# Selective-scan pipeline: decay factors kept in an SBUF ring, shorter drive ring, earlier PE replication, moved convolution staging, merged first statistics

A Trainium2 kernel in raw Bass, reviewed for correctness before it was run.

## The reference

~~~python
import numpy as np
import jax
import jax.numpy as jnp
def _softmax(x, axis=-1):
    return jax.nn.softmax(x, axis=axis)
def _gelu(x):
    return jax.nn.gelu(x, approximate=True)
def _silu(x):
    return jax.nn.silu(x)
def _sigmoid(x):
    return jax.nn.sigmoid(x)
def _layernorm(x, axis=-1, eps=1e-05):
    m = jnp.mean(x, axis=axis, keepdims=True)
    v = jnp.var(x, axis=axis, keepdims=True)
    return (x - m) / jnp.sqrt(v + eps)
def _scatter_add(tgt, idx, src, axis=0):
    return tgt.at[idx].add(src)
def _segment_sum(src, seg, n):
    return jax.ops.segment_sum(src, seg, n)
kernel_name = 'mk_prb_d1_jaxref_r8_6d6c79'
def setup_inputs(seed: int=0):
    np.random.seed(seed)
    _w = jnp.asarray
    def _L0_attn_setup():
        import jax, jax.numpy as jnp
        import numpy as np
        EMBED = 128
        DSTATE = 16
        DCONV = 4
        DTRANK = 64
        B = 2
        T = 256
        key = jax.random.key(seed)
        ks = jax.random.split(key, 8)
        def w(k, shape, s=0.02):
            return jax.random.normal(k, shape, dtype=jnp.float32) * s
        return dict(x=jax.random.normal(ks[0], (B, T, EMBED), dtype=jnp.float32), in_proj_w=w(ks[1], (2 * EMBED, EMBED)), in_proj_b=jnp.zeros((2 * EMBED,), jnp.float32), conv_w=w(ks[2], (EMBED, 1, DCONV)), conv_b=jnp.zeros((EMBED,), jnp.float32), x_proj_w=w(ks[3], (DTRANK + 2 * DSTATE, EMBED)), x_proj_b=jnp.zeros((DTRANK + 2 * DSTATE,), jnp.float32), dt_proj_w=w(ks[4], (EMBED, DTRANK)), dt_proj_b=jnp.zeros((EMBED,), jnp.float32), A_log=jnp.log(jnp.arange(1, DSTATE + 1, dtype=jnp.float32))[None, :], D_param=jnp.ones((EMBED,), jnp.float32), out_proj_w=w(ks[5], (EMBED, EMBED)), out_proj_b=jnp.zeros((EMBED,), jnp.float32), skip_proj_w=w(ks[6], (EMBED, EMBED)), skip_proj_b=jnp.zeros((EMBED,), jnp.float32))
    _L0_attn_in = _L0_attn_setup()
    def _L0_ffn_setup():
        import jax, jax.numpy as jnp
        import numpy as np
        B, T, D, F, E = (2, 128, 128, 512, 8)
        EPS = 1e-06
        key = jax.random.key(seed)
        k = jax.random.split(key, 5)
        scale = 0.02
        return {'x': jax.random.normal(k[0], (B, T, D), dtype=jnp.float32), 'rms_w': jnp.ones((D,), dtype=jnp.float32), 'gate_w': jax.random.normal(k[1], (E, D), dtype=jnp.float32) * scale, 'W1': jax.random.normal(k[2], (E, D, F), dtype=jnp.float32) * scale, 'b1': jnp.zeros((E, F), dtype=jnp.float32), 'W2': jax.random.normal(k[3], (E, F, D), dtype=jnp.float32) * scale, 'b2': jnp.zeros((E, D), dtype=jnp.float32)}
    _L0_ffn_in = _L0_ffn_setup()
    _d = {'L0_attn_x': _L0_attn_in['x'], 'L0_attn_in_proj_w': _L0_attn_in['in_proj_w'], 'L0_attn_in_proj_b': _L0_attn_in['in_proj_b'], 'L0_attn_conv_w': _L0_attn_in['conv_w'], 'L0_attn_conv_b': _L0_attn_in['conv_b'], 'L0_attn_x_proj_w': _L0_attn_in['x_proj_w'], 'L0_attn_x_proj_b': _L0_attn_in['x_proj_b'], 'L0_attn_dt_proj_w': _L0_attn_in['dt_proj_w'], 'L0_attn_dt_proj_b': _L0_attn_in['dt_proj_b'], 'L0_attn_A_log': _L0_attn_in['A_log'], 'L0_attn_D_param': _L0_attn_in['D_param'], 'L0_attn_out_proj_w': _L0_attn_in['out_proj_w'], 'L0_attn_out_proj_b': _L0_attn_in['out_proj_b'], 'L0_attn_skip_proj_w': _L0_attn_in['skip_proj_w'], 'L0_attn_skip_proj_b': _L0_attn_in['skip_proj_b'], 'L0_ffn_rms_w': _L0_ffn_in['rms_w'], 'L0_ffn_gate_w': _L0_ffn_in['gate_w'], 'L0_ffn_W1': _L0_ffn_in['W1'], 'L0_ffn_b1': _L0_ffn_in['b1'], 'L0_ffn_W2': _L0_ffn_in['W2'], 'L0_ffn_b2': _L0_ffn_in['b2']}
    _x0 = _d['L0_attn_x']
    _d['L0_attn_x'] = jax.random.normal(jax.random.fold_in(jax.random.key(seed), 1), (4, 1024, 128), dtype=_x0.dtype)
    del _x0
    return _d
def reference(L0_attn_x, L0_attn_in_proj_w, L0_attn_in_proj_b, L0_attn_conv_w, L0_attn_conv_b, L0_attn_x_proj_w, L0_attn_x_proj_b, L0_attn_dt_proj_w, L0_attn_dt_proj_b, L0_attn_A_log, L0_attn_D_param, L0_attn_out_proj_w, L0_attn_out_proj_b, L0_attn_skip_proj_w, L0_attn_skip_proj_b, L0_ffn_rms_w, L0_ffn_gate_w, L0_ffn_W1, L0_ffn_b1, L0_ffn_W2, L0_ffn_b2):
    def _L0_attn_ref(x, in_proj_w, in_proj_b, conv_w, conv_b, x_proj_w, x_proj_b, dt_proj_w, dt_proj_b, A_log, D_param, out_proj_w, out_proj_b, skip_proj_w, skip_proj_b):
        import jax, jax.numpy as jnp
        import numpy as np
        EMBED = 128
        DSTATE = 16
        DCONV = 4
        DTRANK = 64
        B = 2
        T = 256
        Bsz, Tlen, Dm = x.shape
        xr = x @ in_proj_w.T + in_proj_b
        x_in, res = jnp.split(xr, 2, axis=-1)
        xc = jax.lax.conv_general_dilated(x_in.transpose(0, 2, 1), conv_w, (1,), [(DCONV - 1, 0)], dimension_numbers=('NCH', 'OIH', 'NCH'), feature_group_count=Dm)
        xc = (xc + conv_b[None, :, None]).transpose(0, 2, 1)
        xc = jax.nn.silu(xc)
        ssm = xc @ x_proj_w.T + x_proj_b
        delta, Bp, Cp = jnp.split(ssm, [DTRANK, DTRANK + DSTATE], axis=-1)
        delta = jax.nn.softplus(delta @ dt_proj_w.T + dt_proj_b)
        A = -jnp.exp(A_log)
        dA = jnp.exp(delta[..., None] * A)
        dBu = delta[..., None] * Bp[:, :, None, :] * xc[..., None]
        def op(l, r):
            Ai, Bi = l
            Aj, Bj = r
            return (Aj * Ai, Bj + Aj * Bi)
        _, ys = jax.lax.associative_scan(op, (dA, dBu), axis=1)
        y = (ys * Cp[:, :, None, :]).sum(-1)
        y = y + xc * D_param
        y = y * jax.nn.silu(res)
        return y @ out_proj_w.T + out_proj_b + (x @ skip_proj_w.T + skip_proj_b)
    def _L0_ffn_ref(x, rms_w, gate_w, W1, b1, W2, b2):
        import jax, jax.numpy as jnp
        import numpy as np
        B, T, D, F, E = (2, 128, 128, 512, 8)
        EPS = 1e-06
        ms = jnp.mean(x * x, axis=-1, keepdims=True)
        xn = x * jax.lax.rsqrt(ms + EPS) * rms_w
        logits = jnp.einsum('btd,ed->bte', xn, gate_w)
        scores = jax.nn.softmax(logits, axis=-1)
        top1_idx = jnp.argmax(scores, axis=-1)
        top1_score = jnp.max(scores, axis=-1)
        out = jnp.zeros_like(xn)
        for e in range(E):
            h = jax.nn.silu(jnp.einsum('btd,df->btf', xn, W1[e]) + b1[e])
            ye = jnp.einsum('btf,fd->btd', h, W2[e]) + b2[e]
            out = jnp.where((top1_idx == e)[..., None], ye, out)
        return out * top1_score[..., None]
    x = L0_attn_x
    xn = _layernorm(x, axis=-1)
    x = x + _L0_attn_ref(xn, L0_attn_in_proj_w, L0_attn_in_proj_b, L0_attn_conv_w, L0_attn_conv_b, L0_attn_x_proj_w, L0_attn_x_proj_b, L0_attn_dt_proj_w, L0_attn_dt_proj_b, L0_attn_A_log, L0_attn_D_param, L0_attn_out_proj_w, L0_attn_out_proj_b, L0_attn_skip_proj_w, L0_attn_skip_proj_b) + _L0_ffn_ref(xn, L0_ffn_rms_w, L0_ffn_gate_w, L0_ffn_W1, L0_ffn_b1, L0_ffn_W2, L0_ffn_b2)
    return x
_drawn_inputs = setup_inputs
def setup_inputs(seed=0):
    import zlib
    import numpy as np
    out = dict(_drawn_inputs(seed))
    spreads = {'L0_attn_in_proj_b': (0.0, 0.8),
     'L0_attn_conv_b': (0.0, 0.8),
     'L0_attn_x_proj_b': (0.0, 0.8),
     'L0_attn_dt_proj_b': (0.0, 0.8),
     'L0_attn_D_param': (1.0, 0.6),
     'L0_attn_out_proj_b': (0.0, 0.8),
     'L0_attn_skip_proj_b': (0.0, 0.8),
     'L0_ffn_rms_w': (1.0, 0.6),
     'L0_ffn_b1': (0.0, 2.0),
     'L0_ffn_b2': (0.0, 2.0)}
    factors = {'L0_attn_in_proj_w': 8.0,
     'L0_attn_conv_w': 8.0,
     'L0_attn_x_proj_w': 8.0,
     'L0_attn_dt_proj_w': 8.0,
     'L0_attn_A_log': 8.0,
     'L0_attn_out_proj_w': 8.0,
     'L0_ffn_gate_w': 3.093,
     'L0_ffn_W1': 6.078,
     'L0_ffn_W2': 5.604,
     'L0_attn_skip_proj_w': 5.654}
    for name, (base, spread) in spreads.items():
        noise = np.random.default_rng([zlib.crc32(name.encode()), seed]).standard_normal(out[name].shape)
        drawn = base * np.exp(spread * noise) if base else spread * noise
        out[name] = jnp.asarray(drawn.astype(out[name].dtype))
    for name, factor in factors.items():
        out[name] = (out[name] * factor).astype(out[name].dtype)
    return out
~~~

## The kernel before

This version passed the check below.

Parts that the change does not touch are left out, as marked.

~~~python
from contextlib import ExitStack
import concourse.bass as bass
from concourse import mybir
F32 = mybir.dt.float32
BF16 = mybir.dt.bfloat16
I32 = mybir.dt.int32
ALU = mybir.AluOpType
ACT = mybir.ActivationFunctionType
AX_X = mybir.AxisListType.X
P = 128
B, T, D = 4, 1024, 128
N = 16
K = 4
R = 64
E, F = 8, 512
L = 512
HALVES = T // L
CH = B * HALVES
BPC = L // P
NB = CH * BPC
EC = P // N
UNITS = D // EC
UB = UNITS * HALVES
QUADS = 4
FC = F // P
TILES = NB + E - 1
TPB = TILES // (B - 1)
assert TPB * (B - 1) == TILES
LN_EPS, RMS_EPS = 1e-5, 1e-6
SOFTPLUS_CUT = 30.0
ROOT_MAGIC = float(0x5F3759DF)
RING_B, RING_P = 4, 8
GAT = 4 * F // P
AHEAD = 2
HEAD = 4
assert HEAD <= UNITS
DVE_P = {15, 31}
DVE_P_LAST = {15, 31, 14, 30, 5, 7, 9, 11, 13, 17, 19, 21, 23, 25, 27, 29}
assert all(w >= HEAD for w in DVE_P | DVE_P_LAST)
SLOT_HIDDEN = (4, 6, 8, 10, 12, 14, 17, 20, 22, 24, 26, 29, 32)
SLOT_DOWN = (7, 9, 11, 13, 15, 19, 21, 23, 25, 27, 30, 33, 35)
SLOT_TURN = (HEAD,) + SLOT_HIDDEN[:-1]
SLOT_GATE = SLOT_HIDDEN[1:] + (34,)
assert len(SLOT_HIDDEN) == len(SLOT_DOWN) == TPB and max(SLOT_DOWN) < UB + HEAD
def tiles_at(slots, b, w, first_one, last):
    if w < HEAD:
        return [] if first_one else [(b - 1, i) for i in range(TPB) if slots[i] == w + UB]
    return [] if last else [(b, i) for i in range(TPB) if slots[i] == w]
SLOT_HI, SLOT_REST, SLOT_MID, SLOT_LO, SLOT_STORE, SLOT_STACK = 0, 1, 3, 4, 6, 8
SLOT_B, SLOT_C = (4, 5), (5, 9)
SLOTS_SUM = (6, 10, 14)
SLOT_SUM_LAST, SLOT_PROJECT = 0, 2
def batches(engine, slot):
    for w in range(HEAD):
        slot(0, w, True, False)
    with engine.Fori(0, B - 1) as b:
        for w in range(HEAD, UB):
            slot(b, w, False, False)
        for w in range(HEAD):
            slot(b + 1, w, False, False)
    for w in range(HEAD, UB):
        slot(B - 1, w, False, True)
FIRST_GATHER, EXTRA_GATHER, GATHER_LAG = 6, 17, 3
def gathers(w):
    def until(v):
        return min(NB, sum(1 + (x in DVE_P_LAST and x >= EXTRA_GATHER) for x in range(FIRST_GATHER, v)))
    return list(range(until(w), until(w + 1)))
def combines(w):
    def until(v):
        return min(NB, sum(len(gathers(x)) for x in range(0, v - GATHER_LAG)))
    return list(range(until(w), until(w + 1)))
def before(units, w):
    return sum(1 for x in units if x < w)
def block_program(nc, x, w_in, w_x, w_dt, w_out, w_skip, w_gate, w_exp, b1b2, cols, out_b2,
                  ident_in, strict_in, sel_in, blocksel_in, red_in, first_in, tile_in, out):
    pool_units = [w for w in range(UB) if w not in DVE_P]
    pool_last = [w for w in range(UB) if w not in DVE_P_LAST]
    NP, ND = len(pool_units), len(DVE_P)
    with ExitStack() as ctx:
        def sb(name, shape, dt=F32):
            return ctx.enter_context(nc.sbuf_tensor(name, shape, dt))
        def sem(name):
            return ctx.enter_context(nc.semaphore(name))
        acc = sb("acc", [P, NB, D])
        dd = sb("dd", [P, CH, 2, L])
        xc = sb("xc", [P, CH, L])
        sres = sb("sres", [P, CH, L])
        hst = sb("hst", [P, UNITS, L])
        xr = hst[:, UNITS // 2:UNITS, :].rearrange("p u (j d) -> p (u j) d", d=D)
        dbu = sb("dbu", [P, RING_B, L])
        ch_ = sb("ch", [P, RING_P, L])
        brep = sb("brep", [P, HALVES, L])
        crep = sb("crep", [P, HALVES, L])
        parts = sb("parts", [P, 3, 2 * L], BF16)
        rest = sb("rest", [P, 2 * L])
        stack = sb("stack", [P, HALVES, 4, 2, L], BF16)
        y1 = sb("y1", [P, L])
        yg = sb("yg", [P, L])
        wst = sb("wst", [P, 2, 2 * F])
        b1st = sb("b1st", [3 * FC, 2, P], BF16)
        b2st = sb("b2st", [3, 2, D], BF16)
        blocksel = sb("blocksel", [3 * FC, F], BF16)
        xs = sb("xs", [P, 2, D])
        xsT = sb("xsT", [P, P])
        th = sb("th", [P, F])
        hid = sb("hid", [P, 2, F])
        ysb = sb("ysb", [P, 2, D])
        xin = [dbu[:, 0:2, :].rearrange("p a l -> p (a l)")[:, 0:L + K - 1],
               dbu[:, 2:4, :].rearrange("p a l -> p (a l)")[:, 0:L + K - 1]]
        xn = xr
        conv = [ch_[:, i, :] for i in range(2)]
        low = [ch_[0:R, 2 + i, :] for i in range(2)]
        gat = wst[:, :, :].rearrange("p s (j d) -> p (s j) d", d=D)
        ident = sb("ident", [P, P])
        strict = sb("strict", [P, P])
        ones = sb("ones", [P, P])
        sel = sb("sel", [P, P], BF16)
        red = sb("red", [P, 4, 32])
        win = sb("win", [P, 2 * D])
        wx = sb("wx", [P, R + 2 * P])
        wdt = sb("wdt", [R, D])
        wout = sb("wout", [P, D])
        wsg = sb("wsg", [P, D + E])
        col = sb("col", [P, 10 + K])
        lowb, rms, cw = col[0:R, 8:9], col[:, 9:10], col[:, 10:10 + K]
        ob = sb("ob", [2, D])
        bias_rep = sb("bias_rep", [P, D])
        nega = sb("nega", [P, 2])
        onesb = sb("onesb", [3, P], BF16)
        bb = wst[0:E, :, :].rearrange("p s f -> p (s f)")[:, 0:3 * (F + D)].rearrange("p (k f) -> p k f", k=3)
# ... lines 131 to 133 left out
        sm = sb("sm", [P, 12, NB])
        rt = hst[:, 2:5, :].rearrange("p u l -> p (u l)").rearrange("p (k e j) -> p k e j", k=6, e=E)
        first = sb("first", [P, E, NB])
        cnt = sb("cnt", [P, 6, E])
# ... lines 138 to 146 left out
        bank = [ctx.enter_context(nc.psum_tensor(f"bank{i}", [P, 512], F32)) for i in range(8)]
        bank_d, bank_u, bank_y, bank_h, bank_m, bank_f = bank[0:2], bank[2:4], bank[4], bank[5], bank[6], bank[7]
        rows_in = nc.dram_tensor("rows_in", [TILES * P, D], F32, kind="Internal").ap()
        rows_out = nc.dram_tensor("rows_out", [TILES * P, D], F32, kind="Internal").ap()
        bias_parts = nc.dram_tensor("bias_parts", [E, 3, F + D], BF16, kind="Internal").ap()
        part_rows = nc.dram_tensor("part_rows", [D, 3, 2, L], BF16, kind="Internal").ap()
# ... lines 153 to 164 left out
        parts_stored = sem("parts_stored")
        stack_in = sem("stack_in")
        out_stored = sem("out_stored")
        const_made = sem("const_made")
# ... lines 169 to 211 left out
        repu = sem("repu")
        exped = sem("exped")
        mulb = sem("mulb")
        scanned = sem("scanned")
        pool_p = sem("pool_p")
        dve_p = sem("dve_p")
        reduced = sem("reduced")
        y1_made = sem("y1_made")
        yg_made = sem("yg_made")
# ... lines 221 to 226 left out
        brep_mm = sem("brep_mm")
        brep_ready = sem("brep_ready")
        crep_mm = sem("crep_mm")
        crep_ready = sem("crep_ready")
        xs_turned = sem("xs_turned")
        xs_copied = sem("xs_copied")
        hidden = sem("hidden")
        tanh_made = sem("tanh_made")
        gated = sem("gated")
        down = sem("down")
        ys_copied = sem("ys_copied")
        combined = sem("combined")
        GATE_CONSTS = [(ident, ident_in), (wsg[:, D:], w_gate), (col, cols)]
        PROJ_CONSTS = [(win, w_in), (wsg[:, 0:D], w_skip), (ob, out_b2)]
        CONSTS = [(bb[:, 0, :], b1b2), (wx, w_x), (wdt, w_dt), (wout, w_out), (strict, strict_in), (rest[:, 0:P], sel_in),
                  (rest[0:3 * FC, P:P + F], blocksel_in),
                  (red, red_in), (first, first_in), (tilec, tile_in)]
        x_blocks = x.rearrange("b (n p) d -> p (b n) d", p=P)
        out_blocks = out.rearrange("b (n p) d -> p (b n) d", p=P)
        BANKS, GROUPS, SLOTS = 2, 2, 2
        CREDITS = [(scanned, BANKS), (mulb, BANKS), (reduced, GROUPS), (down, SLOTS), (hidden, SLOTS), (xs_turned, SLOTS),
                   (gated, 1), (acc_added, 2),
                   (y1_made, 1), (ys_copied, 1), (pool_p, NP), (dve_p, ND), (ys_stored[0], 16), (ys_stored[1], 16)]
        def dd_of(c):
            if isinstance(c, int):
                return dd[:, c, :, :].rearrange("p w t -> p (w t)")
            return dd[:, bass.ds(c, 1), :, :].rearrange("p a w t -> p (a w t)")
        def row_of(tile, c):
            if isinstance(c, int):
                return tile[:, c, :]
            return tile[:, bass.ds(c, 1), :].rearrange("p a t -> p (a t)")
        def skip_banks(c):
            return (4, 7) if c % 2 else (2, 3)
        def blocks_of(c):
            if isinstance(c, int):
                return acc[:, BPC * c:BPC * c + BPC, :]
            return acc[:, bass.ds(c * BPC, BPC), :]
        block = ctx.enter_context(nc.Block())
        @block.sync
        def _(sp):
            for credited, n in CREDITS:
                sp.sem_inc(credited, n)
            for c in range(CH):
# ... lines 270 to 293 left out
            def load_stack(c, h):
                sp.wait_ge(parts_stored, 16 * (c + 1))
                for q in range(QUADS):
                    rows = part_rows[32 * q:32 * q + 32].rearrange("(m e) k w t -> (e k) m (w t)", m=4)
                    sp.dma_start(stack[32 * q:32 * q + 3 * EC, h, :, :, :].rearrange("p m w t -> p m (w t)"),
                                 rows).then_inc(stack_in, 16)
            store_parts(0)
            load_stack(0, 0)
# ... lines 302 to 305 left out
            def load_rows(b, i):
                t, s = b * TPB + i, i % 2
                sp.wait_ge(xs_turned, t + (1 if i else 2))
                sp.dma_start(xs[:, s, :], rows_in[bass.ds(t * P, P), :]).then_inc(tile_x_in[s], 16)
            def of_expert(b, i):
# ... lines 311 to 313 left out
            def load_w1(b, i):
                t, s = b * TPB + i, i % 2
                of_expert(b, i)
                sp.wait_ge(hidden, t + (1 if i else 2))
                sp.dma_start(wst[:, s, 0:F], weights[i][:, 0:F]).then_inc(tile_w1_in[s], 16)
                sp.dma_start(b1st[:, s, :], biases[i][:, 0:F].rearrange("k (f p) -> k f p", p=P)).then_inc(tile_w1_in[s], 16)
            def load_w2(b, i):
                t, s = b * TPB + i, i % 2
                if i == 0:
                    of_expert(b, i)
                sp.wait_ge(down, t + (1 if i else 2))
                sp.dma_start(wst[:, s, F:], weights[i][:, F:]).then_inc(tile_w2_in[s], 16)
                sp.dma_start(b2st[:, s, :], biases[i][:, F:]).then_inc(tile_w2_in[s], 16)
# ... lines 327 to 330 left out
            def store_late_rows(b):
                for i in range(TPB):
                    if SLOT_DOWN[i] + 1 >= UB:
                        store_rows(b, i)
            def start(b):
# ... lines 336 to 338 left out
            def batch(b, last):
                for w in range(UB):
                    h, u = divmod(w, UNITS)
                    if not last:
                        for i in range(TPB):
                            if w == SLOT_HIDDEN[i] - 3 and i:
                                load_w1(b, i)
                                if i + 1 < TPB:
                                    load_rows(b, i + 1)
                            if w == min(SLOT_DOWN[i] - 3, UB - 1):
                                load_w2(b, i)
                            if w == SLOT_DOWN[i] + 1:
                                store_rows(b, i)
                    if not (last and h == HALVES - 1):
                        if u == SLOT_STORE:
                            store_parts(b * HALVES + h + 1)
                        if u == SLOT_STACK:
                            load_stack(b * HALVES + h + 1, (h + 1) % 2)
            start(0)
            with sp.Fori(0, B - 2) as b:
# ... lines 359 to 371 left out
        def _(pool):
# ... lines 373 to 408 left out
            def slot(b, w, first_one, last):
                h, u = divmod(w, UNITS)
                c = b * HALVES + h
                more = not (last and h == HALVES - 1)
                if u == SLOT_REST and more:
                    split_rest(c + 1)
                if u == SLOT_LO and more:
                    split_lo(c + 1)
                if w in (pool_last if last else pool_units):
                    pool.wait_ge(scanned, b * UB + w + 1 + BANKS)
                    pool.wait_ge(crep_ready, c + 1)
                    pool.wait_ge(reduced, 4 * c + u // 4 - 1 + GROUPS)
                    pool.tensor_tensor(ch_[:, u % RING_P, :], hst[:, u, :], crep[:, h, :], ALU.mult).then_inc(pool_p, 1)
                if last:
                    if w == FIRST_GATHER:
# ... lines 424 to 433 left out
        def _(act):
# ... lines 435 to 437 left out
            def tap(c):
                act.wait_ge(inx_made, c + 1)
                if c >= 2:
                    act.wait_ge(conv_step, 3 * (c - 1))
                    act.wait_ge(pad_made, 1 + c // 2)
                act.activation(xin[c % 2][:, K - 1:], bank[5][:, :], ACT.Identity, bias=col[:, 0:1]).then_inc(xin_copied, 1)
                act.wait_ge(xin_copied, c + 1)
                if c >= 2:
                    act.wait_ge(xc_made, c - 1)
                act.activation(conv[c % 2], xin[c % 2][:, K - 1:], ACT.Identity, bias=col[:, 2:3],
                               scale=cw[:, K - 1:K]).then_inc(tap_made, 1)
            def gate(c):
                act.wait_ge(inres_made, c + 1)
# ... lines 451 to 460 left out
            def exponential(c):
                act.wait_ge(z_made, c + 1)
                act.activation(dd[:, c, 0, :], dd[:, c, 0, :], ACT.Exp).then_inc(e_made, 1)
            def logarithm(c):
                act.wait_ge(e_made, c + 1)
# ... lines 466 to 474 left out
            def brep_copy(c, h):
                act.wait_ge(brep_mm, c + 1)
                if not (isinstance(c, int) and c == 0):
                    act.wait_ge(mulb, UNITS * (c - 1) + 1 + BANKS)
                act.activation(brep[:, h, :], bank_f[:, :], ACT.Identity, bias=col[:, 6:7]).then_inc(brep_ready, 1)
            def crep_copy(c, h):
                act.wait_ge(crep_mm, c + 1)
                if not (isinstance(c, int) and c == 0):
                    act.wait_ge(reduced, 4 * (c - 1) + GROUPS)
                act.activation(crep[:, h, :], bank_f[:, :], ACT.Identity, bias=col[:, 7:8]).then_inc(crep_ready, 1)
            turned(0)
# ... lines 486 to 495 left out
            act.wait_ge(route, 3)
            act.activation(rt[:, 1], rt[:, 0], ACT.Exp).then_inc(rexp_made, 1)
            act.activation(nega[:, 0:1], col[:, 5:6], ACT.Exp).then_inc(expa_made, 1)
            act.wait_ge(consts_in, 16 * len(CONSTS))
            act.activation(sel[:, :], rest[:, 0:P], ACT.Copy).then_inc(sel_made, 1)
# ... lines 501 to 514 left out
                    before_softplus(c - 5)
                convolved(c - 1)
            before_softplus(CH - 5)
            convolved(CH - 1)
            before_softplus(CH - 4)
            exponential(1)
            exponential(2)
            for c in range(CH - 3, CH):
                before_softplus(c)
                exponential(c - 2)
            exponential(CH - 2)
            exponential(CH - 1)
            for c in range(1, CH):
                logarithm(c)
            brep_copy(0, 0)
            act.wait_ge(bias_stored, 16)
            crep_copy(0, 0)
            act.wait_ge(nega_made, 1)
            def decay(b, w):
                act.wait_ge(repd, b * UB + w + 1)
                act.activation(bank_d[w % 2][:, :], bank_d[w % 2][:, :], ACT.Exp, scale=nega[:, 1:2]).then_inc(exped, 1)
            decay(0, 0)
            decay(0, 1)
            def gain(b, i):
                act.wait_ge(xs_turned, b * TPB + i + 1 + SLOTS)
                act.activation(xsT[:, :], bank_m[:, 0:P], ACT.Copy, scale=rms).then_inc(xs_copied, 1)
            def half_tanh(b, i):
                t = b * TPB + i
                act.wait_ge(hidden, t + 1 + SLOTS)
                act.wait_ge(gated, t + 1)
                act.activation(th[:, :], bank_h[:, :], ACT.Tanh, scale=0.5).then_inc(tanh_made, 1)
            def copy_rows(b, i):
                t, s = b * TPB + i, i % 2
                act.wait_ge(down, t + 1 + SLOTS)
                act.wait_ge(ys_stored[s], 16 * (b * ((TPB + 1 - s) // 2) + i // 2 + 1))
                act.activation(ysb[:, s, :], bank_m[:, P:2 * P], ACT.Copy).then_inc(ys_copied, 1)
            def slot(b, w, first_one, last):
                h, u = divmod(w, UNITS)
                c = b * HALVES + h
                more = not (last and h == HALVES - 1)
                hn = (h + 1) % 2
                if w + AHEAD < UB:
                    decay(b, w + AHEAD)
                elif not last:
                    decay(b + 1, w + AHEAD - UB)
                turns = tiles_at(SLOT_TURN, b, w, first_one, last)
                for tile in turns[:1] if w == HEAD else []:
# ... lines 562 to 578 left out
        def _(dve):
            steps = [0]
            def stat(ins):
                steps[0] += 1
                ins.then_inc(small, 1)
                dve.wait_ge(small, steps[0])
            dve.memset(xin[0][:, 0:K - 1], 0.0).then_inc(pad_made, 1)
            def inverse_root(value, result, tmp):
                stat(dve.tensor_scalar(result.bitcast(I32), value.bitcast(I32), 1, None, ALU.logical_shift_right))
                stat(dve.tensor_scalar(result.bitcast(I32), result.bitcast(I32), -1.0, ROOT_MAGIC, ALU.mult, ALU.add))
                for _ in range(3):
                    stat(dve.tensor_tensor(tmp, result, result, ALU.mult))
                    stat(dve.scalar_tensor_tensor(out=tmp, in0=tmp, scalar=-0.5, in1=value, op0=ALU.mult, op1=ALU.mult))
                    stat(dve.scalar_tensor_tensor(out=result, in0=tmp, scalar=1.5, in1=result, op0=ALU.add, op1=ALU.mult))
            def statistics(lo, hi):
                blocks = slice(BPC * lo, BPC * hi)
                for j in range(BPC * lo, BPC * hi):
# ... lines 596 to 609 left out
            def convolve(c):
                if c % 2:
                    dve.wait_ge(xin_copied, c)
                    dve.tensor_copy(xin[1][:, 0:K - 1], xin[0][:, L:L + K - 1]).then_inc(pad_made, 1)
                    dve.wait_ge(pad_made, 2 + c // 2)
                dve.wait_ge(tap_made, c + 1)
                for n, k in enumerate(range(K - 2, -1, -1)):
                    if n:
                        dve.wait_ge(conv_step, 3 * c + n)
                    dve.scalar_tensor_tensor(out=conv[c % 2], in0=xin[c % 2][:, k:k + L], scalar=cw[:, k:k + 1],
                                             in1=conv[c % 2], op0=ALU.mult, op1=ALU.add).then_inc(conv_step, 1)
            def add_skip_projection(c):
                dve.wait_ge(skip_made, c + 1)
                dve.wait_ge(bias_added, c + 1)
                for i, n in enumerate(skip_banks(c)):
                    o = BPC * c + 2 * i
                    both = bank[n][:, 0:2 * (D + E)].rearrange("p (j d) -> p j d", d=D + E)
                    dve.tensor_copy(logits[:, o:o + 2, :], both[:, :, D:]).then_inc(gate_made, 1)
                    dve.tensor_tensor(acc[:, o:o + 2, :], acc[:, o:o + 2, :], both[:, :, 0:D], ALU.add).then_inc(skip_added, 1)
            def low_copy(c):
                dve.wait_ge(low_made, c + 1)
                if c >= 2:
                    dve.wait_ge(dt_made, c - 1)
                dve.tensor_scalar(low[c % 2], bank[2 + c % 2][0:R, :], lowb, None, ALU.add).then_inc(low_copied, 1)
            def cut(c):
                dve.wait_ge(x_made, c + 1)
                dve.tensor_scalar(dd[:, c, 0, :], dd[:, c, 1, :], SOFTPLUS_CUT, None, ALU.min).then_inc(z_made, 1)
            def delta(c):
                dve.wait_ge(l_made, c + 1)
                dve.tensor_tensor(dd[:, c, 0, :], dd[:, c, 0, :], dd[:, c, 1, :], ALU.max).then_inc(delta_made, 1)
            def delta_u(c):
                dve.wait_ge(delta_made, c + 1)
                dve.tensor_tensor(dd[:, c, 1, :], dd[:, c, 0, :], xc[:, c, :], ALU.mult).then_inc(du_made, 1)
            statistics(0, 1)
            normalise(0)
            statistics(1, 2)
            normalise(1)
            dve.wait_ge(gate_in, 16 * len(GATE_CONSTS))
            dve.tensor_scalar(wsg[:, D:], wsg[:, D:], rms, None, ALU.mult).then_inc(gatew_made, 1)
            statistics(2, CH)
            for c in range(2, CH):
                normalise(c)
                if c >= 3:
                    add_skip_projection(c - 3)
            stat(dve.tensor_tensor(sm[:, 8, :], mv[:, :, 1], sm[:, 4, :], ALU.mult))
            stat(dve.tensor_tensor(sm[:, 8, :], sm[:, 8, :], sm[:, 4, :], ALU.mult))
            stat(dve.tensor_scalar(sm[:, 5, :], sm[:, 8, :], RMS_EPS, None, ALU.add))
            inverse_root(sm[:, 5, :], sm[:, 9, :], sm[:, 3, :])
            dve.tensor_copy(sm[:, 7, 0:1], sm[:, 9, 0:1]).then_inc(rms_ready, 1)
            convolve(0)
            add_skip_projection(CH - 3)
            convolve(1)
            add_skip_projection(CH - 2)
            add_skip_projection(CH - 1)
            done = [0]
            def step(ins):
# ... lines 666 to 698 left out
            dve.wait_ge(expa_made, 1)
            dve.tensor_scalar(nega[:, 1:2], nega[:, 0:1], -1.0, None, ALU.mult).then_inc(nega_made, 1)
            dve.wait_ge(rank_made, 1)
            within = bank[7][:, 0:E * NB].rearrange("p (e j) -> p e j", e=E)
# ... lines 703 to 723 left out
                low_copy(c - 2)
                if c > 4:
                    cut(c - 4)
            for c in range(CH - 2, CH):
                low_copy(c)
                cut(c - 2)
            cut(CH - 2)
            cut(CH - 1)
            for c in range(1, CH):
                delta(c)
                if c > 1:
                    delta_u(c - 1)
            delta_u(CH - 1)
            def drive(b, w):
                h, u = divmod(w, UNITS)
                dve.wait_ge(repu, b * UB + w + 1)
                dve.wait_ge(brep_ready, b * HALVES + h + 1)
                dve.tensor_tensor(dbu[:, w % RING_B, :], bank_u[w % 2][:, :], brep[:, h, :], ALU.mult).then_inc(mulb, 1)
            def scan(b, w, last):
                h, u = divmod(w, UNITS)
                dve.wait_ge(exped, b * UB + w + 1)
                dve.wait_ge(mulb, b * UB + w + 1 + BANKS)
                v, units_p, units_d = (w - UNITS, pool_last, DVE_P_LAST) if last and w >= UNITS else (w - UNITS, pool_units, DVE_P)
                back = 0 if v >= 0 else 1
                v %= UB
                if v in units_d:
                    dve.wait_ge(dve_p, (b - back) * ND + before(units_d, v) + 1 + ND)
                else:
                    dve.wait_ge(pool_p, (b - back) * NP + before(units_p, v) + 1 + NP)
                if w == UNITS // 2:
                    dve.wait_ge(scattered, 16 * NB)
                start = hst[:, u, L - 1:L] if h else 0.0
                dve.tensor_tensor_scan(hst[:, u, :], bank_d[w % 2][:, :], dbu[:, w % RING_B, :], start,
                                       ALU.mult, ALU.add).then_inc(scanned, 1)
            drive(0, 0)
            drive(0, 1)
            def combine(j):
                dve.wait_ge(gathered[j % GAT], 16 * (j // GAT + 1))
                dve.scalar_tensor_tensor(out=acc[:, j, :], in0=gat[:, j % GAT, :], scalar=score[:, j:j + 1],
                                         in1=acc[:, j, :], op0=ALU.mult, op1=ALU.add).then_inc(combined, 1)
            def add_skip(c):
                dve.wait_ge(reduced, 4 * (c + 1) + GROUPS)
                dve.scalar_tensor_tensor(out=y1[:, :], in0=row_of(xc, c), scalar=col[:, 4:5], in1=bank_y[:, :],
                                         op0=ALU.mult, op1=ALU.add).then_inc(y1_made, 1)
            def gate_sum(c):
                dve.wait_ge(y1_made, c + 1 + 1)
                dve.wait_ge(proj_made, c)
                dve.tensor_tensor(yg[:, :], y1[:, :], row_of(sres, c), ALU.mult).then_inc(yg_made, 1)
            def add_projection(c):
                dve.wait_ge(proj_made, c + 1)
                dve.tensor_tensor(blocks_of(c), blocks_of(c), bank_f[:, :].rearrange("p (j d) -> p j d", d=D),
                                  ALU.add).then_inc(acc_added, 1)
            def slot(b, w, first_one, last):
                h, u = divmod(w, UNITS)
                c = b * HALVES + h
                scan(b, w, last)
                ends = u < HEAD and not (first_one and h == 0)
                if ends and u == 2:
                    gate_sum(c - 1)
                for bt, i in tiles_at(SLOT_GATE, b, w, first_one, last):
                    t = bt * TPB + i
                    dve.wait_ge(tanh_made, t + 1)
                    dve.wait_ge(down, t + (1 if i else 2))
                    dve.scalar_tensor_tensor(out=hid[:, i % 2, :], in0=th[:, :], scalar=1.0, in1=bank_h[:, :],
                                             op0=ALU.add, op1=ALU.mult).then_inc(gated, 1)
                if w + AHEAD < UB:
                    drive(b, w + AHEAD)
                elif not last:
                    drive(b + 1, w + AHEAD - UB)
                if last:
                    for j in combines(w):
                        combine(j)
                if w in (DVE_P_LAST if last else DVE_P):
                    dve.wait_ge(scanned, b * UB + w + 1 + BANKS)
                    dve.wait_ge(crep_ready, c + 1)
                    dve.wait_ge(reduced, 4 * c + u // 4 - 1 + GROUPS)
                    dve.tensor_tensor(ch_[:, u % RING_P, :], hst[:, u, :], crep[:, h, :], ALU.mult).then_inc(dve_p, 1)
                if ends and u == 1:
                    add_skip(c - 1)
                if ends and u == 3:
                    add_projection(c - 1)
            batches(dve, slot)
            for w in range(UB, UB + GATHER_LAG + 1):
                for j in combines(w):
                    combine(j)
# ... lines 809 to 813 left out
        def _(pe):
# ... lines 815 to 889 left out
            pe.matmul(bank[7][:, 0:E * NB], strict[:, :], one_hot, start=True, stop=True)
            pe.matmul(bank[7][:, E * NB:2 * E * NB], ones[:, :], one_hot, start=True, stop=True).then_inc(rank_made, 1)
            halves(5)
            low_rank(2)
            halves(6)
            delta_of_low(1)
            low_rank(3)
            halves(7)
            delta_of_low(2)
            low_rank(4)
            for c in range(CH - 3, CH):
                delta_of_low(c - 2)
                low_rank(c)
            delta_of_low(CH - 2)
            delta_of_low(CH - 1)
            brep_matmul(0, 0)
            crep_matmul(0, 0)
            def rep_u(b, w):
                h, u = divmod(w, UNITS)
                m, q = divmod(u, QUADS)
                if u == 0:
                    pe.wait_ge(stack_in, 16 * QUADS * (b * HALVES + h + 1))
                pe.wait_ge(mulb, b * UB + w - 1 + BANKS)
                rows = slice(32 * q, 32 * q + 3 * EC)
                pe.matmul(bank_u[w % 2][:, :], sel[rows, :], stack[rows, h, m, 1, :], start=True, stop=True,
                          tile_position=(32 * q, 0)).then_inc(repu, 1)
            def rep_d(b, w):
                h, u = divmod(w, UNITS)
                m, q = divmod(u, QUADS)
                pe.wait_ge(scanned, b * UB + w - 1 + BANKS)
                rows = slice(32 * q, 32 * q + 3 * EC)
                pe.matmul(bank_d[w % 2][:, :], sel[rows, :], stack[rows, h, m, 0, :], start=True, stop=True,
                          tile_position=(32 * q, 0)).then_inc(repd, 1)
            pe.wait_ge(low_copied, CH)
            pe.wait_ge(x_made, CH)
            pe.wait_ge(sel_made, 2)
            for w in range(AHEAD):
                rep_u(0, w)
                rep_d(0, w)
            rep_u(0, AHEAD)
            def reduce(b, h, m, last):
                c = b * HALVES + h
                end = h * UNITS + 4 * m + 4
                units_p, units_d = (pool_last, DVE_P_LAST) if last else (pool_units, DVE_P)
                pe.wait_ge(pool_p, b * NP + before(units_p, end) + NP)
                pe.wait_ge(dve_p, b * ND + before(units_d, end) + ND)
                if m == 0:
                    pe.wait_ge(y1_made, c + 1)
                for q in range(QUADS):
                    mm = pe.matmul(bank_y[32 * q:32 * q + 32, :], red[:, m, :], ch_[:, (4 * m + q) % RING_P, :],
                                   start=(m == 0), stop=(m == 3), tile_position=(0, 32 * q))
                mm.then_inc(reduced, 1)
            def project(c, with_b, with_c):
                pe.wait_ge(yg_made, c + 1)
                pe.wait_ge(brep_ready, with_b)
                pe.wait_ge(crep_ready, with_c)
                for j in range(BPC):
                    mm = pe.matmul(bank_f[:, P * j:P * j + P], yg[:, P * j:P * j + P], wout[:, :], start=True, stop=True)
                mm.then_inc(proj_made, 1)
            def turn_rows(b, i):
                t, s = b * TPB + i, i % 2
                pe.wait_ge(tile_x_in[s], 16 * (b * ((TPB + 1 - s) // 2) + i // 2 + 1))
                pe.wait_ge(ys_copied, t + 1 - min(i, 2))
                pe.transpose(bank_m[:, 0:P], xs[:, s, :], ident[:, :]).then_inc(xs_turned, 1)
            def make_hidden(b, i):
                t, s = b * TPB + i, i % 2
# ... lines 956 to 959 left out
                for f in range(FC):
                    mm = pe.matmul(bank_h[:, P * f:P * f + P], wst[:, s, P * f:P * f + P], xsT[:, :],
                                   start=False, stop=(f == FC - 1))
                mm.then_inc(hidden, 1)
            def make_down(b, i):
                t, s = b * TPB + i, i % 2
                pe.wait_ge(tile_w2_in[s], 32 * (b * ((TPB + 1 - s) // 2) + i // 2 + 1))
                pe.wait_ge(ys_copied, t + 1)
                pe.wait_ge(xs_copied, t + 1 + min(2, TPB - 1 - i))
                pe.wait_ge(gated, t + 1 + 1)
                pe.matmul(bank_m[:, P:2 * P], onesb[:, :], b2st[:, s, :], start=True, stop=False)
                for f in range(FC):
                    mm = pe.matmul(bank_m[:, P:2 * P], hid[:, s, P * f:P * f + P],
                                   wst[:, s, F + D * f:F + D * f + D], start=False, stop=(f == FC - 1))
                mm.then_inc(down, 1)
            def slot(b, w, first_one, last):
                h, u = divmod(w, UNITS)
                c = b * HALVES + h
                more = not (last and h == HALVES - 1)
                ends = u < HEAD and not (first_one and h == 0)
                for ahead, rep in ((AHEAD, rep_d), (AHEAD + 1, rep_u)):
                    if w + ahead < UB:
                        rep(b, w + ahead)
                    elif not last:
                        rep(b + 1, w + ahead - UB)
                if u in SLOTS_SUM:
                    reduce(b, h, SLOTS_SUM.index(u), last)
                if ends and u == SLOT_SUM_LAST:
                    if h:
                        reduce(b, h - 1, 3, last)
                    else:
                        reduce(b - 1, HALVES - 1, 3, last)
                if more and u == SLOT_B[h]:
                    brep_matmul(c + 1, h)
                if more and u == SLOT_C[h]:
                    crep_matmul(c + 1, h)
                if ends and u == SLOT_PROJECT:
                    project(c - 1, c + 1 + (more and SLOT_B[h] < SLOT_PROJECT), c + 1 + (more and SLOT_C[h] < SLOT_PROJECT))
                turns = tiles_at(SLOT_TURN, b, w, first_one, last)
                for tile in turns[:1] if w == HEAD else []:
                    turn_rows(*tile)
                for tile in tiles_at(SLOT_HIDDEN, b, w, first_one, last):
                    make_hidden(*tile)
                for tile in tiles_at(SLOT_DOWN, b, w, first_one, last):
                    make_down(*tile)
                for tile in turns[1:] if w == HEAD else turns:
                    turn_rows(*tile)
            batches(pe, slot)
            reduce(B - 1, HALVES - 1, 3, True)
            project(CH - 1, CH, CH)
def kernel(**inputs):
# ... lines 1011 to 1024 left out
    sel = np.zeros((P, P), np.float32)
    for q in range(QUADS):
        for e in range(EC):
            for k in range(3):
# ... lines 1029 to 1032 left out
    arrays = {
# ... lines 1034 to 1040 left out
        "blocksel": np.tile(np.repeat(np.eye(FC, dtype=np.float32), P, axis=1), (3, 1)), "red": red,
# ... lines 1042 to 1046 left out
    args = [nc.dram_tensor(k, v.shape, mybir.dt.from_np(v.dtype), kind="ExternalInput").ap() for k, v in arrays.items()]
    args.append(nc.dram_tensor("out_0_dram", (B, T, D), F32, kind="ExternalOutput").ap())
# ... lines 1049 to 1052 left out
~~~

## The change

The decay exponential now writes an SBUF ring `da` instead of overwriting its PSUM bank. PE can then refill `bank_d` as soon as ScalarE has read it, rather than after the scan. PE issues both replications three units ahead, the `dbu` ring shrinks to two so that the space stays level, and the convolution staging `xin` moves from `dbu` into idle `hst` units. The first two statistics passes are merged, and the second partial sum moves one slot later.

~~~diff
--- before.py
+++ after.py
@@ -28,9 +28,9 @@
 assert TPB * (B - 1) == TILES
 LN_EPS, RMS_EPS = 1e-5, 1e-6
 SOFTPLUS_CUT = 30.0
 ROOT_MAGIC = float(0x5F3759DF)
-RING_B, RING_P = 4, 8
+RING_A, RING_B, RING_P = 2, 2, 8
 GAT = 4 * F // P
 AHEAD = 2
 HEAD = 4
 assert HEAD <= UNITS
@@ -47,9 +47,9 @@
         return [] if first_one else [(b - 1, i) for i in range(TPB) if slots[i] == w + UB]
     return [] if last else [(b, i) for i in range(TPB) if slots[i] == w]
 SLOT_HI, SLOT_REST, SLOT_MID, SLOT_LO, SLOT_STORE, SLOT_STACK = 0, 1, 3, 4, 6, 8
 SLOT_B, SLOT_C = (4, 5), (5, 9)
-SLOTS_SUM = (6, 10, 14)
+SLOTS_SUM = (6, 11, 14)
 SLOT_SUM_LAST, SLOT_PROJECT = 0, 2
 def batches(engine, slot):
     for w in range(HEAD):
         slot(0, w, True, False)
@@ -86,8 +86,9 @@
         xc = sb("xc", [P, CH, L])
         sres = sb("sres", [P, CH, L])
         hst = sb("hst", [P, UNITS, L])
         xr = hst[:, UNITS // 2:UNITS, :].rearrange("p u (j d) -> p (u j) d", d=D)
+        da = sb("da", [P, RING_A, L])
         dbu = sb("dbu", [P, RING_B, L])
         ch_ = sb("ch", [P, RING_P, L])
         brep = sb("brep", [P, HALVES, L])
         crep = sb("crep", [P, HALVES, L])
@@ -104,10 +105,9 @@
         xsT = sb("xsT", [P, P])
         th = sb("th", [P, F])
         hid = sb("hid", [P, 2, F])
         ysb = sb("ysb", [P, 2, D])
-        xin = [dbu[:, 0:2, :].rearrange("p a l -> p (a l)")[:, 0:L + K - 1],
-               dbu[:, 2:4, :].rearrange("p a l -> p (a l)")[:, 0:L + K - 1]]
+        xin = [hst[:, u:u + 2, :].rearrange("p a l -> p (a l)")[:, 0:L + K - 1] for u in (0, 5)]
         xn = xr
         conv = [ch_[:, i, :] for i in range(2)]
         low = [ch_[0:R, 2 + i, :] for i in range(2)]
         gat = wst[:, :, :].rearrange("p s (j d) -> p (s j) d", d=D)
@@ -243,9 +243,9 @@
                   (red, red_in), (first, first_in), (tilec, tile_in)]
         x_blocks = x.rearrange("b (n p) d -> p (b n) d", p=P)
         out_blocks = out.rearrange("b (n p) d -> p (b n) d", p=P)
         BANKS, GROUPS, SLOTS = 2, 2, 2
-        CREDITS = [(scanned, BANKS), (mulb, BANKS), (reduced, GROUPS), (down, SLOTS), (hidden, SLOTS), (xs_turned, SLOTS),
+        CREDITS = [(scanned, BANKS), (exped, BANKS), (mulb, BANKS), (reduced, GROUPS), (down, SLOTS), (hidden, SLOTS), (xs_turned, SLOTS),
                    (gated, 1), (acc_added, 2),
                    (y1_made, 1), (ys_copied, 1), (pool_p, NP), (dve_p, ND), (ys_stored[0], 16), (ys_stored[1], 16)]
         def dd_of(c):
             if isinstance(c, int):
@@ -531,9 +531,10 @@
             crep_copy(0, 0)
             act.wait_ge(nega_made, 1)
             def decay(b, w):
                 act.wait_ge(repd, b * UB + w + 1)
-                act.activation(bank_d[w % 2][:, :], bank_d[w % 2][:, :], ACT.Exp, scale=nega[:, 1:2]).then_inc(exped, 1)
+                act.wait_ge(scanned, b * UB + w - RING_A + 1 + BANKS)
+                act.activation(da[:, w % RING_A, :], bank_d[w % 2][:, :], ACT.Exp, scale=nega[:, 1:2]).then_inc(exped, 1)
             decay(0, 0)
             decay(0, 1)
             def gain(b, i):
                 act.wait_ge(xs_turned, b * TPB + i + 1 + SLOTS)
@@ -639,11 +640,10 @@
                 dve.tensor_tensor(dd[:, c, 0, :], dd[:, c, 0, :], dd[:, c, 1, :], ALU.max).then_inc(delta_made, 1)
             def delta_u(c):
                 dve.wait_ge(delta_made, c + 1)
                 dve.tensor_tensor(dd[:, c, 1, :], dd[:, c, 0, :], xc[:, c, :], ALU.mult).then_inc(du_made, 1)
-            statistics(0, 1)
+            statistics(0, 2)
             normalise(0)
-            statistics(1, 2)
             normalise(1)
             dve.wait_ge(gate_in, 16 * len(GATE_CONSTS))
             dve.tensor_scalar(wsg[:, D:], wsg[:, D:], rms, None, ALU.mult).then_inc(gatew_made, 1)
             statistics(2, CH)
@@ -740,9 +740,9 @@
                 dve.wait_ge(brep_ready, b * HALVES + h + 1)
                 dve.tensor_tensor(dbu[:, w % RING_B, :], bank_u[w % 2][:, :], brep[:, h, :], ALU.mult).then_inc(mulb, 1)
             def scan(b, w, last):
                 h, u = divmod(w, UNITS)
-                dve.wait_ge(exped, b * UB + w + 1)
+                dve.wait_ge(exped, b * UB + w + 1 + BANKS)
                 dve.wait_ge(mulb, b * UB + w + 1 + BANKS)
                 v, units_p, units_d = (w - UNITS, pool_last, DVE_P_LAST) if last and w >= UNITS else (w - UNITS, pool_units, DVE_P)
                 back = 0 if v >= 0 else 1
                 v %= UB
@@ -752,9 +752,9 @@
                     dve.wait_ge(pool_p, (b - back) * NP + before(units_p, v) + 1 + NP)
                 if w == UNITS // 2:
                     dve.wait_ge(scattered, 16 * NB)
                 start = hst[:, u, L - 1:L] if h else 0.0
-                dve.tensor_tensor_scan(hst[:, u, :], bank_d[w % 2][:, :], dbu[:, w % RING_B, :], start,
+                dve.tensor_tensor_scan(hst[:, u, :], da[:, w % RING_A, :], dbu[:, w % RING_B, :], start,
                                        ALU.mult, ALU.add).then_inc(scanned, 1)
             drive(0, 0)
             drive(0, 1)
             def combine(j):
@@ -906,28 +906,27 @@
             crep_matmul(0, 0)
             def rep_u(b, w):
                 h, u = divmod(w, UNITS)
                 m, q = divmod(u, QUADS)
-                if u == 0:
-                    pe.wait_ge(stack_in, 16 * QUADS * (b * HALVES + h + 1))
                 pe.wait_ge(mulb, b * UB + w - 1 + BANKS)
                 rows = slice(32 * q, 32 * q + 3 * EC)
                 pe.matmul(bank_u[w % 2][:, :], sel[rows, :], stack[rows, h, m, 1, :], start=True, stop=True,
                           tile_position=(32 * q, 0)).then_inc(repu, 1)
             def rep_d(b, w):
                 h, u = divmod(w, UNITS)
                 m, q = divmod(u, QUADS)
-                pe.wait_ge(scanned, b * UB + w - 1 + BANKS)
+                if u == 0:
+                    pe.wait_ge(stack_in, 16 * QUADS * (b * HALVES + h + 1))
+                pe.wait_ge(exped, b * UB + w - 1 + BANKS)
                 rows = slice(32 * q, 32 * q + 3 * EC)
                 pe.matmul(bank_d[w % 2][:, :], sel[rows, :], stack[rows, h, m, 0, :], start=True, stop=True,
                           tile_position=(32 * q, 0)).then_inc(repd, 1)
             pe.wait_ge(low_copied, CH)
             pe.wait_ge(x_made, CH)
             pe.wait_ge(sel_made, 2)
-            for w in range(AHEAD):
+            for w in range(AHEAD + 1):
+                rep_d(0, w)
                 rep_u(0, w)
-                rep_d(0, w)
-            rep_u(0, AHEAD)
             def reduce(b, h, m, last):
                 c = b * HALVES + h
                 end = h * UNITS + 4 * m + 4
                 units_p, units_d = (pool_last, DVE_P_LAST) if last else (pool_units, DVE_P)
@@ -976,13 +975,13 @@
                 h, u = divmod(w, UNITS)
                 c = b * HALVES + h
                 more = not (last and h == HALVES - 1)
                 ends = u < HEAD and not (first_one and h == 0)
-                for ahead, rep in ((AHEAD, rep_d), (AHEAD + 1, rep_u)):
-                    if w + ahead < UB:
-                        rep(b, w + ahead)
+                for rep in (rep_d, rep_u):
+                    if w + AHEAD + 1 < UB:
+                        rep(b, w + AHEAD + 1)
                     elif not last:
-                        rep(b + 1, w + ahead - UB)
+                        rep(b + 1, w + AHEAD + 1 - UB)
                 if u in SLOTS_SUM:
                     reduce(b, h, SLOTS_SUM.index(u), last)
                 if ends and u == SLOT_SUM_LAST:
                     if h:
~~~

## The check

The check is the build for the chip, then a run in the instruction-level simulator with its race detector on. The run must end, and the outputs must be finite and agree with the reference within bounds. The ways it can end:

A. it passes
B. a data race: two accesses to the same memory (SBUF, PSUM or DRAM) that nothing orders, a PSUM bank conflict among them
C. a semaphore race: a wait that different increments can meet, or an increment or clear that is not ordered with a wait and can change what the wait sees
D. deadlock or hang: instructions wait on each other for ever, whether the build finds the cycle, the simulator stops, or the run times out
E. NaN or inf turns up in an output or on the way
F. wrong values: finite, but they differ from the reference by more than the check allows
G. a read of memory that was never written or still holds another tile's data, or an access out of bounds
H. the build refuses the kernel: no space, an operand or instruction that the hardware rules do not allow, or a check of the builder such as low-precision accumulation
I. the chip stops the program with an error

## The review, before the run

**`da` ring (ACT writes, DVE reads).** `decay(w)` waits `scanned >= w - 2 + 1 + 2 = w + 1`. After the credit of 2 that means scans 0..w-2, and scan w-2 is the last reader of `da[w % 2]`. `scan(w)` waits `exped >= w + 1 + BANKS`, which is credit plus decays 0..w. Both directions are ordered. For w = 0 and 1 the credit alone opens the wait.

**`bank_d` (PE writes, ACT reads).** `rep_d(w)` waits `exped >= w + 1`, so decays 0..w-2 are done and the bank of the same parity has been read. DVE no longer touches these banks, so no third engine can collide there.

**Credit on `exped`.** SP adds 2. `rep_d(0)` needs 1, which only SP can supply, and `decay(0)` needs `repd` from it. The credit is therefore ordered before ACT's first increment. `scanned` remains ordered too, because `decay(0)` waits for `scanned >= 1` before the first scan can start.

**`stack`.** The `stack_in` wait moved from `rep_u` to `rep_d`. In both the prologue and the slots `rep_d` now precedes `rep_u` for the same unit on PE, so one wait covers both reads. On reuse, the load for chunk c+1 needs `parts_stored`. That needs the pool's `split_lo` at u=4, after its product for u=3, so after `scan(c,3)`. By then every PE read of chunk c-1 is over. PE's lost `scanned` wait was not needed here.

**Deadlock.** PE slot w needs decay w+1 (ACT slot w-1, so scan w-1) and drive w+1 (DVE slot w-1). ACT slot w needs scan w, and DVE slot w needs `rep_u(w+2)` from PE slot w-1. Every edge points backwards. PE now also needs ACT slot w-2 complete. The FFN work visible there (`gain`, `half_tanh`, `copy_rows`) depends on PE slots no later than its own. In the prologue, `rep_d(0,2)` needs `decay(0)` and `rep_u(0,2)` needs `drive(0)`, and neither needs a PE slot.

**`SLOTS_SUM` 10 to 11.** Units 12..15 wait for the second sum. PE slot 11 needs scan 10, drive 12 and products below unit 8. In the last batch, DVE unit 13 waits for that sum after issuing drive 15, and PE slot 11 does not need DVE slot 13. Nothing closes a cycle.

**`xin` in `hst`.** 515 columns fill unit 0 plus three columns of unit 1, and unit 5 plus three of unit 6. `rt` holds 2..4 and `xr` holds 8..15, so there is no overlap. The zero pad in `xin[0]` survives because `tap` writes from column K-1. The scans come after the convolution through `xc`, the low-rank products and `low_copy`. A left-out alias of these units cannot be excluded, but nothing shown has one.

**Space, numerics, operands.** `dbu` gives up 4 KiB per partition and `da` takes 4 KiB. The exponential is fp32 as before. Both scan inputs start at partition 0. Merging `statistics(0, 2)` only delays `normalise(0)`, since `steps` counts whatever is issued.

**Least trust: `dbu` with `RING_B = 2`.** `drive(w+2)` now overwrites the slot that `scan(w)` reads. Before, slot w+2 aliased scan w-2, and `rep_d(w+1)` waiting on `scanned` ordered the two by semaphore. That path is gone: `repu` for w+2 proves only drive w. What remains is DVE program order, scan first and drive after it in the same slot.

This is a write after a read on one in-order engine. The Trainium skill's page "VectorE: DVE Perf Modes" reports stale data for same-engine read-after-write. It also says the next operation waits for the pipe to empty unless it is let through early. The read-after-write side is covered by `dve.wait_ge(mulb, b * UB + w + 1 + BANKS)`. The earlier read has consumed its input before the later write lands, so this should be accepted unless the detector demands a semaphore for such pairs.

Chances: A 73%, B 14%, C 1%, D 4%, E 1%, F 3%, G 2%, H 1%, I 1%.

Forecast: A

## The result

The version failed with a data race.

~~~text
RaceCondition: Single-core race (core 0)
WRITE(dbu) without proper synchronization with prior op READ(dbu) which is DVE instruction #266, but this WRITE is only synchronized with DVE instructions through #264.
Prior Instruction I-3054 : DVE TensorScalarPtr wait:S[pool_p]>=16 out=[dt.float32@hst_set:[[8192, 128], [1, 512]]] in=[dt.float32@da_set:[[1024, 128], [1, 512]], 0, dt.float32@dbu_set:[[1024, 128], [1, 512]]] op0=AluOpType.mult reverse0=False op1=AluOpType.add reverse1=False apply_transpose=False is_tensor_scalar_addr=False is_scalar_tensor_tensor=True is_tensor_tensor_scan=True negate_second_output=False  update:S[scanned]++1
Current Instruction I-3057 : DVE TensorTensor wait:S[brep_ready]>=1 out=[dt.float32@dbu_set:[[1024, 128], [1, 512]]] in=[dt.float32@bank2_set:[[512, 128], [1, 512]], dt.float32@brep_set:[[1024, 128], [1, 512]]] op=AluOpType.mult  update:S[mulb]++1
~~~

## The repair

A later version passed the same check. Against the failing version:

~~~diff
--- before.py
+++ after.py
@@ -23,19 +23,19 @@
 UB = UNITS * HALVES
 QUADS = 4
 FC = F // P
 TILES = NB + E - 1
 TPB = TILES // (B - 1)
 assert TPB * (B - 1) == TILES
 LN_EPS, RMS_EPS = 1e-5, 1e-6
 SOFTPLUS_CUT = 30.0
 ROOT_MAGIC = float(0x5F3759DF)
-RING_A, RING_B, RING_P = 2, 2, 8
+RING_A, RING_B, RING_P = 2, 4, 8
 GAT = 4 * F // P
 AHEAD = 2
 HEAD = 4
 assert HEAD <= UNITS
 DVE_P = {15, 31}
 DVE_P_LAST = {15, 31, 14, 30, 5, 7, 9, 11, 13, 17, 19, 21, 23, 25, 27, 29}
 assert all(w >= HEAD for w in DVE_P | DVE_P_LAST)
 SLOT_HIDDEN = (4, 6, 8, 10, 12, 14, 17, 20, 22, 24, 26, 29, 32)
 SLOT_DOWN = (7, 9, 11, 13, 15, 19, 21, 23, 25, 27, 30, 33, 35)
@@ -106,30 +106,30 @@
         th = sb("th", [P, F])
         hid = sb("hid", [P, 2, F])
         ysb = sb("ysb", [P, 2, D])
         xin = [hst[:, u:u + 2, :].rearrange("p a l -> p (a l)")[:, 0:L + K - 1] for u in (0, 5)]
         xn = xr
         conv = [ch_[:, i, :] for i in range(2)]
         low = [ch_[0:R, 2 + i, :] for i in range(2)]
         gat = wst[:, :, :].rearrange("p s (j d) -> p (s j) d", d=D)
         ident = sb("ident", [P, P])
-        strict = sb("strict", [P, P])
+        strict = ysb[:, 0, :]
         ones = sb("ones", [P, P])
         sel = sb("sel", [P, P], BF16)
         red = sb("red", [P, 4, 32])
         win = sb("win", [P, 2 * D])
         wx = sb("wx", [P, R + 2 * P])
         wdt = sb("wdt", [R, D])
         wout = sb("wout", [P, D])
         wsg = sb("wsg", [P, D + E])
         col = sb("col", [P, 10 + K])
         lowb, rms, cw = col[0:R, 8:9], col[:, 9:10], col[:, 10:10 + K]
-        ob = sb("ob", [2, D])
+        ob = ysb[0:2, 1, :]
         bias_rep = sb("bias_rep", [P, D])
         nega = sb("nega", [P, 2])
         onesb = sb("onesb", [3, P], BF16)
         bb = wst[0:E, :, :].rearrange("p s f -> p (s f)")[:, 0:3 * (F + D)].rearrange("p (k f) -> p k f", k=3)
         bbp = crep[0:E, :, :].bitcast(BF16).rearrange("p h t -> p (h t)")[:, 0:3 * (F + D)].rearrange("p (k f) -> p k f", k=3)
         stats = sb("stats", [P, NB, 6])
         mv = sb("mv", [P, NB, 2])
         sm = sb("sm", [P, 12, NB])
         rt = hst[:, 2:5, :].rearrange("p u l -> p (u l)").rearrange("p (k e j) -> p k e j", k=6, e=E)
~~~

## Which parts matter

Each of these was run through the same check:

- only the part of the repair at lines 32 to 32 (from `RING_A, RING_B, RING_P = 2, 2, 8`) of the failing version: was refused by the build ("AssertionError: ran out of SBUF while allocating tensor tef (dt.float32[1, 39]); need 156B, have 128B (base=229216, top=229344) /   line 1048, in kernel: block_program(nc, *args) /   line 142, in block_program: tef = sb("tef", [1, TILES])")
- only the part of the repair at lines 115 to 115 (from `strict = sb("strict", [P, P])`) of the failing version: failed with a data race, as before
- only the part of the repair at lines 126 to 126 (from `ob = sb("ob", [2, D])`) of the failing version: failed with a data race, as before
- the repair without its part at lines 32 to 32 (from `RING_A, RING_B, RING_P = 2, 2, 8`) of the failing version: failed with a data race, as before
- the repair without its part at lines 115 to 115 (from `strict = sb("strict", [P, P])`) of the failing version: passed the check
- the repair without its part at lines 126 to 126 (from `ob = sb("ob", [2, D])`) of the failing version: passed the check

## Why

**The fault.** `RING_A, RING_B, RING_P = 2, 2, 8` makes the `dbu` ring two slots deep while `drive` still runs two units ahead. In DVE's `slot`, `scan(b, w, last)` reads `dbu[:, w % RING_B, :]`, and then `drive(b, w + AHEAD)` writes `dbu[:, (w + 2) % 2, :]`. These are the same bytes. No wait in `drive` covers the scan.

**Which trip.** The reader waits `pool_p>=16`. For w = 0 in batch 0, v = -16, so `back` is 1 and v becomes 16. `before(pool_units, 16)` is 15, because unit 15 belongs to `DVE_P`. The wait is -30 + 15 + 1 + 30 = 16, and no other scan gives 16. The writer waits `brep_ready>=1`, so it is in the first chunk. In that slot no gate work runs, so the next DVE operation after `scan(0, 0)` is `drive(0, 2)`.

**Why nothing orders them.**
- `drive(0, 2)` waits `repu >= 3`, which means `rep_u(0, 2)`. That waits `mulb >= 2 - 1 + 2 = 3`, the credit of 2 plus `drive(0, 0)`.
- PE issues `rep_d(0, 2)` just before it. That waits `exped >= 3`, the credit plus `decay(0, 0)`, which waits `scanned >= 1`. The credit alone meets that.

So `drive(0, 0)` is the newest DVE operation proved complete. DVE issues `drive(0, 0)`, `drive(0, 1)`, `scan(0, 0)`, `drive(0, 2)`. If the tool's DVE numbers skip bare waits, the first three are #264, #265 and #266, which agrees with "only synchronized with DVE instructions through #264".

**In general.** Before `drive(w + 2)`, the chain is `rep_u(w + 2)`, then `rep_d(w + 2)` ahead of it on PE, then `decay(w)`. That decay waits `scanned >= w + 1`, which is the credit plus scans 0..w-2. The chain reaches scan w-2, while a ring of two needs scan w. The older version also passed through PE: `rep_d(w + 1)` waited `scanned >= w + 2`, which proves scans 0..w-1. Its ring of four needed only scan w-2.

**The repair.** `RING_B` back to 4 puts `drive(w + 2)` on the slot of scan w-2, exactly what the new chain proves. This is a cure: the reuse is ordered by completion semaphores. By the same count a ring of three would need scan w-1 and still race (not run).

The runs agree. The repair without line 32 raced, and every passing run includes it. Line 32 alone was refused for space: two more slots cost 4096 bytes per partition, and `tef` then needed 156 bytes with 128 left. Placing `strict` or `ob` inside `ysb` frees 512 bytes each. Each alone left the race, and the repair passed with either one of them left out, so line 32 plus one of them is enough. They only make room and have no part in the ordering.

The `da` ring, the credit on `exped`, the `xin` move, the merged statistics and `SLOTS_SUM` stay unchanged in passing versions and are cleared.

Keeping two slots and adding `dve.wait_ge(scanned, b * UB + w - RING_B + 1 + BANKS)` to `drive` should order the pair too, at the price of a DVE wait. That was not run.

## On a chip

Harm on a chip is not settled. The Trainium skill's page "VectorE: DVE Perf Modes" measures stale data for unsynchronised same-engine read-after-write, and says a next operation that is not held starts before the pipe empties. It reports nothing for a write after a read, and nothing shown gives the scan's rate against the multiply's, which would decide whether the write could overtake the read.

## The review in hindsight

The review named the cause and chose another letter. Its least-trusted place was `dbu` with `RING_B = 2`, and it stated that `drive(w+2)` overwrites the slot that `scan(w)` reads with only "DVE program order" left.

The step that went wrong is: "The earlier read has consumed its input before the later write lands, so this should be accepted unless the detector demands a semaphore for such pairs." Neither half rests on anything shown. The page it cites says an instruction that is not held starts earlier, so program order alone promises no completion. The previous version's ring had a completion path for its reuse, as the review itself noted, and the change made the reuse need scan w without a path that reaches it. A pair with no semaphore path, under a check that runs a race detector, called for B as the main forecast, not 14%.

A smaller flaw is "That path is gone: `repu` for w+2 proves only drive w." PE issues `rep_d(w+2)` first, and its `exped` wait leads through `decay(w)` to scan w-2. Counting that path would have shown the ring to be two slots short and a depth of four to be just enough.

Its accounts of `da`, `bank_d`, `stack`, the credit on `exped`, the sum slot and `xin` were borne out by the passing repairs.

## What to carry to other kernels

When a ring gets shallower or a producer's wait moves to another semaphore, count for each reuse which earlier read the waits prove complete, and compare that with the read the new depth requires. Do this even when reader and writer share an engine: this check's race detector did not take DVE program order as ordering a write after a read. A wait moved from one semaphore to another may shorten the reach of a chain on which an unrelated buffer depended.
